# A change to a kernel

A Trainium2 kernel in raw Bass. Each change is traced through the code before it is run; then its result is given, and at the end why.

## The inputs

From the reference program:

~~~python
kernel_name = 'mk_sandwich_d2_jaxref_r8_24cd88'
~~~

The reference program's inputs, by name, type and shape:

~~~text
L0_attn_x: float32 [4, 512, 256]
L0_attn_w_qkv: float32 [6144, 256]
L0_attn_w_o: float32 [256, 2048]
L0_ffn_ln_w: float32 [256]
L0_ffn_ff_ln_w: float32 [256]
L0_ffn_wq: float32 [256, 2048]
L0_ffn_wk: float32 [256, 512]
L0_ffn_wv: float32 [256, 512]
L0_ffn_wo: float32 [2048, 256]
L0_ffn_wg: float32 [256, 16]
L0_ffn_w1: float32 [16, 256, 256]
L0_ffn_w3: float32 [16, 256, 256]
L0_ffn_w2: float32 [16, 256, 256]
L1_attn_ln_q_g: float32 [256]
L1_attn_ln_q_b: float32 [256]
L1_attn_Wq: float32 [256, 256]
L1_attn_bq: float32 [256]
L1_attn_ln_kv_g: float32 [256]
L1_attn_ln_kv_b: float32 [256]
L1_attn_Wkv: float32 [256, 512]
L1_attn_bkv: float32 [512]
L1_attn_ln_h_g: float32 [16]
L1_attn_ln_h_b: float32 [16]
L1_attn_Wo: float32 [256, 256]
L1_attn_bo: float32 [256]
L1_ffn_gate_w: float32 [16, 256]
L1_ffn_w_gate_up: float32 [16, 256, 352]
L1_ffn_w_down: float32 [16, 176, 256]
L1_ffn_shared_gate_up: float32 [256, 704]
L1_ffn_shared_down: float32 [352, 256]
~~~

## The kernel

This version passes the check below. Parts that the changes do not touch are left out, as marked.

~~~python
import numpy as np
from contextlib import ExitStack
import concourse.bass as bass
from concourse import mybir
F32 = mybir.dt.float32
F32R = mybir.dt.float32r
ALU = mybir.AluOpType
ACT = mybir.ActivationFunctionType
AX = mybir.AxisListType
ds = bass.ds
IOA = bass.IndirectOffsetOnAxis
I32 = mybir.dt.int32
U32 = mybir.dt.uint32
P = 128
BATCH, SEQ, DIM = 4, 512, 256
TOKENS = BATCH * SEQ
TILES = TOKENS // P
TB = SEQ // P
KD = DIM // P
EPS = 1e-5
A_HEADS, A_HD, WINDOW = 16, 128, 64
A_SPAN = P + WINDOW
A_SCALE = float(1.0 / np.sqrt(A_HD))
NEG = -1e30
EXPERTS, SHARED, TOP_K = 16, 2, 4
M0_HIDDEN, M1_HIDDEN = 256, 176
class Chain:
    def __init__(self, eng, sem):
        self.eng, self.sem, self.n, self.base = eng, sem, 0, 0
# ... lines 30 to 33 left out
    def wait(self, mark=None):
        self.eng.wait_ge(self.sem, self.n + self.base if mark is None else mark)
class Core:
# ... lines 37 to 39 left out
    def sb(self, name, shape, dt=F32):
        return self.ctx.enter_context(self.nc.sbuf_tensor(name, shape, dt))
    def sem(self, name):
        self.sems.append(self.nc.alloc_semaphore(name=name))
        return self.sems[-1]
    def free_semaphores(self):
# ... lines 46 to 52 stand in the diff
        def sb(name, shape, dt=F32):
            return st.enter_context(nc.sbuf_tensor(name, shape, dt))
# ... lines 55 to 65 stand in the diff
        pt = sb("a_pt", [P, TB, A_SPAN])
        ot = sb("a_ot", [P, 2, TOKENS])
        p_q, p_k, p_v = pb("p_q", [P, SEQ]), pb("p_k", [P, SEQ]), pb("p_v", [P, SEQ])
        p_s = pb("p_s", [P, 2, SEQ])
        p_t, p_t2 = pb("p_t", [P, SEQ]), pb("p_t2", [P, SEQ])
# ... lines 71 to 78 stand in the diff
        s_v = sem("a_s_v")
        s_sc = sem("a_s_sc")
        s_mx = sem("a_s_mx")
        s_exp = sem("a_s_exp")
# ... lines 83 to 91 left out
        s_d = sem("a_s_d")
        def on(eng, sem_, value):
            if not isinstance(value, int) or value > 0:
                eng.wait_ge(sem_, value)
# ... lines 96 to 121 stand in the diff
                if isinstance(i, int):
                    return 0 <= i * U + u - back < PAIRS * U
# ... lines 124 to 149 stand in the diff
                    on(pe, s_mx, n)
                    if out_of(u) is not None and alive(i, u, 3):
                        pe.wait_ge(s_ya, outs_before(i, u) + 1)
                    for t in range(TB):
                        lo = WINDOW if t == 0 else 0
                        mm = pe.matmul(scores[:, t // 2, t % 2, lo:A_SPAN], q_r[:, u % 2, t * P:(t + 1) * P],
                                       k_r[:, u % 2, t * P - WINDOW + lo:(t + 1) * P], start=True, stop=True)
                    mm.then_inc(s_sc, 1)
                def turn(i, u):
                    n, slot = i * U + u - 2, u % 2
                    pe.wait_ge(s_pn, n + 1)
                    on(pe, s_pto, n)
                    for t in range(TB):
                        pe.transpose(p_t[:, t * P:(t + 1) * P], s_m[:, slot, t, WINDOW:A_SPAN], c.ident[:, :])
                    for t in range(1, TB):
                        mm = pe.transpose(p_t2[0:WINDOW, t * P:(t + 1) * P], s_m[:, slot, t, 0:WINDOW], c.ident[:, :])
# ... lines 166 to 177 stand in the diff
                    n, b = i * U + u - 3, out_of(u)
                    done = outs_before(i, u)
                    on(pe, s_ya, done)
                    pe.wait_ge(s_wo, (i + (0 if u >= 3 else -1)) * 16 + 16)
                    pe.wait_ge(s_ot, n + 1)
                    pe.wait_ge(s_mx, n + 3 if alive(i, u, 0) else PAIRS * U)
                    for t in range(TB):
                        for slot in range(2):
                            tok = b * SEQ + t * P
                            mm = pe.matmul(yps[:, t // 2, t % 2, :], ot[:, slot, tok:tok + P], wo[:, slot, :],
                                           start=(slot == 0), stop=(slot == 1))
                    mm.then_inc(s_y, 1)
                def step(i, u):
                    if alive(i, u, 0):
                        qk(i, u, 0, p_q)
                        qk(i, u, 1, p_k)
                    if out_of(u) is not None and alive(i, u, 3):
# ... lines 195 to 201 stand in the diff
                    if alive(i, u, 0):
                        scores_of(i, u)
                passes(pe, step)
            @block.scalar
            def _(act):
                def turned(i, u):
                    n = i * U + u - 2
                    act.wait_ge(s_tr, n + 1)
                    on(act, s_ov, n)
                    act.activation(pt[:, :, 0:P], p_t[:, :].rearrange("p (t n) -> p t n", t=TB), ACT.Copy)
                    act.activation(pt[WINDOW:P, 0:TB - 1, P:A_SPAN],
                                   p_t2[0:WINDOW, P:].rearrange("p (t n) -> p t n", t=TB - 1)[:, :, 0:WINDOW],
# ... lines 214 to 222 stand in the diff
                    slot, b = v // BATCH, v % BATCH
                    act.wait_ge(s_ov, n + 1)
                    if slot == 0:
                        on(act, s_y, i * BATCH - BATCH + b + 1)
                    act.activation(ot[:, slot, b * SEQ:(b + 1) * SEQ], p_o[:, :], ACT.Copy).then_inc(s_ot, 1)
                def exp(i, u):
                    n = i * U + u
# ... lines 230 to 232 left out
                        x = act.activation(s_m[:, u % 2, t, lo:], s_m[:, u % 2, t, lo:], ACT.Exp, bias=nmx[:, u % 2, t:t + 1],
                                           scale=A_SCALE, accum_out=den[:, u % 2, t:t + 1])
                    x.then_inc(s_exp, 1)
# ... lines 236 to 253 stand in the diff
                    dve.tensor_tensor(prod[0:H, 2 * j + 1, :], bank[H:P, :], c.sinA[H:P, :], ALU.mult)
                    dve.tensor_tensor(prod[H:P, 2 * j + 1, :], bank[0:H, :], c.sinA[0:H, :], ALU.mult).then_inc(s_prod, 1)
                def mask(i, u):
                    n = i * U + u
                    dve.wait_ge(s_sc, n + 1)
                    on(dve, s_tr, n - 1)
# ... lines 260 to 267 left out
                def inverse(i, u):
                    n, slot = i * U + u - 1, (u - 1) % 2
                    dve.wait_ge(s_exp, n + 1)
                    on(dve, s_pn, n - 1)
                    dve.reciprocal(rden[:, slot, :], den[:, slot, :]).then_inc(s_rd, 1)
# ... lines 273 to 279 left out
                def step(i, u):
                    if alive(i, u, 0):
                        rope(i, u, 0, p_q)
                    if alive(i, u, 1):
                        inverse(i, u)
                    if alive(i, u, 0):
                        rope(i, u, 1, p_k)
                    if out_of(u) is not None and alive(i, u, 3):
                        add_y(i, u)
                    if alive(i, u, 0):
                        mask(i, u)
                dve.memset(c.Y[:, :, :], 0.0)
                dve.memset(s_m[:, :, 0, 0:WINDOW], 0.0)
                dve.memset(pt[0:WINDOW, :, P:A_SPAN], 0.0).then_inc(s_z, 1)
# ... lines 294 to 296 left out
            def _(pool):
                def rope(i, u, j, dst):
                    n = i * U + u
                    pool.wait_ge(s_prod, 2 * n + 1 + j)
                    on(pool, s_sc, n - 1)
                    pool.tensor_tensor(dst[:, u % 2, :], prod[:, 2 * j, :], prod[:, 2 * j + 1, :], ALU.add).then_inc(s_rope, 1)
                def normalise(i, u):
                    n, slot = i * U + u - 1, (u - 1) % 2
                    pool.wait_ge(s_rd, n + 1)
                    pool.tensor_tensor(s_m[:, slot, :, :], s_m[:, slot, :, :],
                                       rden[:, slot, :].rearrange("p (t o) -> p t o", o=1).to_broadcast([P, TB, A_SPAN]),
                                       ALU.mult).then_inc(s_pn, 1)
                def step(i, u):
                    if alive(i, u, 0):
                        rope(i, u, 0, q_r)
                    if alive(i, u, 1):
# ... lines 313 to 318 stand in the diff
def skewed(steps):
    for at in range(min(steps), GROUPS + max(steps)):
        for level in sorted(steps):
            if 0 <= at - level < GROUPS:
                steps[level](at - level)
def norm_stage(nc, c, name, x_dram=None, add=None, residual=True, post=None, outs=(), out_dram=None,
               fetch=None, store=None, keep=None, acc=None, gate=None,
               rows_in=None, base=False):
    with ExitStack() as st:
        def sb(n, shape, dt=F32):
            return st.enter_context(nc.sbuf_tensor(f"{name}_{n}", shape, dt))
        def sem(n):
            return c.sem(f"{name}_{n}")
# ... lines 332 to 335 left out
        sdy, sdx, sdn = sb("sdy", [P, TILES]), sb("sdx", [P, TILES]), sb("sdn", [P, TILES])
        rsy, rsx, rsn = sb("rsy", [P, TILES]), sb("rsx", [P, TILES]), sb("rsn", [P, TILES])
        p_t = [st.enter_context(nc.psum_tensor(f"{name}_pt{i}", [P, SEQ], F32)) for i in range(4)]
# ... lines 339 to 345 stand in the diff
        s_sum = [sem(f"sum_loaded{g}") for g in range(GROUPS)] if acc else None
        part = [c.Y if not base else sb("part0", [P, TILES, DIM]), sb("part1", [P, TILES, DIM])] if acc else None
        s_base, = sems(base, "base_added")
# ... lines 349 to 354 left out
        s_hi, = sems(split, "high_part")
# ... lines 356 to 362 left out
        with nc.Block() as block:
            @block.sync
            def _(sp):
                if x_dram is not None:
                    for g in range(GROUPS):
                        sp.dma_start(c.X[:, g * TB:(g + 1) * TB, :],
                                     x_dram[g].rearrange("(t p) d -> p t d", p=P)).then_inc(s_ld, 16)
                        sp.wait_ge(s_ld, 16 * (g + 1))
                if acc:
                    for g in range(GROUPS):
                        for dst, src in zip(part, acc):
                            sp.dma_start(dst[:, g * TB:(g + 1) * TB, :], rows_of(src, g)).then_inc(s_sum[g], 16)
# ... lines 375 to 389 left out
            def _(dve):
# ... lines 391 to 410 left out
                def scaled(src, mv, rs, ready, dst, done):
                    def do(g):
                        dve.wait_ge(ready, g + 1)
                        for t in tiles(g):
                            x = dve.tensor_scalar(dst(t), src[:, t, :], mv[:, t, 0:1], rs[:, t:t + 1],
                                                  ALU.subtract, ALU.mult)
                        x.then_inc(done, 1)
                    return do
# ... lines 419 to 425 stand in the diff
                                x = dve.scalar_tensor_tensor(lo[:, k, g * SEQ:(g + 1) * SEQ], p_t[2 * (g % 2) + k][:, :],
                                                             1.0 if scale is None else scale[:, k:k + 1],
                                                             hi[:, k, g * SEQ:(g + 1) * SEQ].bitcast(F32),
                                                             ALU.mult, ALU.subtract)
                            continue
                        for k in range(KD):
                            to, src = dst[:, k, g * SEQ:(g + 1) * SEQ], p_t[2 * (g % 2) + k][:, :]
# ... lines 433 to 439 left out
                steps = {}
# ... lines 441 to 445 left out
                if has_y:
                    if base:
                        steps[-1] = add_base
                    steps[0] = stats(c.Y, sty, s_sty, y_ready)
                    steps[1] = mean(sty, s_sty, mvy, s_mvy)
                    steps[3] = inverse(sdy, s_sdy, rsy, s_rsy)
                    steps[4] = scaled(c.Y, mvy, rsy, s_rsy, lambda t: c.Y[:, t, :], s_yn)
# ... lines 453 to 484 left out
            def _(act):
# ... lines 486 to 504 left out
                def rms_rows(g):
                    act.wait_ge(s_rsn, g + 1)
                    for t in tiles(g):
                        x = act.activation(src_rows(t), c.XN[:, t, :], ACT.Copy, scale=rsn[:, t:t + 1])
                    x.then_inc(s_rows, 1)
                def norm(g):
                    act.wait_ge(s_scr, TB * (g + 1))
                    a, b = g * TB, (g + 1) * TB
# ... lines 513 to 519 stand in the diff
                                                   ACT.Copy, scale=1.0 if scale is None else scale[:, k:k + 1])
                            x.then_inc(s_hi, 1)
                def store_rows(g):
                    act.wait_ge(s_rows if post else s_xn, g + 1)
# ... lines 524 to 529 stand in the diff
                    steps[2] = root(mvy, s_mvy, sdy, s_sdy)
                if has_xn:
                    steps[8] = root(mvx, s_mvx, sdx, s_sdx)
                if post == "rms":
                    steps[11], steps[12], steps[15] = squares, rms, rms_rows
                if post == "ln":
                    steps[11], steps[12] = squares, norm
                    steps[13] = root(mvn, s_mvn, sdn, s_sdn)
                skewed(steps)
            def logits(pe, g):
# ... lines 540 to 542 left out
                for t in tiles(g):
                    for k in range(KD):
                        x = pe.matmul(c.p_lg[:, t * EXPERTS:(t + 1) * EXPERTS], c.HT[:, k, t * P:(t + 1) * P], c.gw[:, k, :],
# ... lines 546 to 563 left out
B_HEADS, B_KV, B_HD = 32, 8, 64
B_PAIRS = B_KV // 2
B_REP = B_HEADS // B_KV
B_UNITS = B_PAIRS * B_REP
def attention1(nc, c, w_dram, wo_dram, cos_dram, sin_dram):
    ITEMS = 2 * TB
# ... lines 570 to 573 left out
    VLAG = CLAG + 1
    TOTAL = B_UNITS * ITEMS
    LOADS = {}
# ... lines 577 to 587 left out
    with ExitStack() as st:
        def sb(name, shape, dt=F32):
            return st.enter_context(nc.sbuf_tensor("b_" + name, shape, dt))
        def pb(name):
            return st.enter_context(nc.psum_tensor("b_" + name, [P, SEQ], F32))
        def sem(name):
            return c.sem("b_" + name)
# ... lines 595 to 599 left out
        v_s = sb("v", [P, TB, B_PAIRS * P])
# ... lines 601 to 606 left out
        pt = sb("pt", [P, 2, 2, TB, SEQ])
        ot_halves = (c.Y[:, :, :].rearrange("p (m a) d -> p m (a d)", a=2), sb("ot", [P, B_UNITS // 2, SEQ]))
        p_proj, p_s, p_t = [pb("pj0"), pb("pj1")], [pb("s0"), pb("s1")], [pb("t0"), pb("t1")]
        p_o, p_y = pb("o"), pb("y")
        p_s.append(p_y)
        s_w, s_z, s_h = sem("weights"), sem("zeros"), sem("h_copied")
        s_proj, s_prod, s_rope, s_kp = sem("projected"), sem("read"), sem("rotated"), sem("k_padded")
# ... lines 614 to 622 left out
        with nc.Block() as block:
            @block.sync
            def _(sp):
                sp.dma_start(w[:, :, :, :, :], w_dram).then_inc(s_w, 16)
                sp.dma_start(cos[:, :], cos_dram).then_inc(s_w, 16)
                sp.dma_start(sin[:, :], sin_dram).then_inc(s_w, 16)
                sp.dma_start(wo[:, :, :], wo_dram).then_inc(s_w, 16)
                sp.wait_ge(s_w, 64)
            @block.tensor
            def _(pe):
                def project(b, kind, m, part=None):
                    at = LOADS[kind, m]
                    bank = p_proj[at % 2]
                    if part != 1:
                        pe.wait_ge(s_prod, b * NPROJ + (at - 1 if at > 0 else 0))
# ... lines 638 to 644 left out
                    if part != 0:
                        x.then_inc(s_proj, 1)
# ... lines 647 to 678 left out
                pe.wait_ge(s_w, 64)
                pe.wait_ge(s_z, 1)
                with pe.Fori(0, BATCH) as b:
# ... lines 682 to 686 left out
                    for g in range(TOTAL + VLAG + TB):
# ... lines 688 to 697 left out
                        at = g - ITEMS - VLAG
# ... lines 699 to 708 left out
            def _(act):
# ... lines 710 to 716 left out
                def copy_out(b, m):
                    act.wait_ge(s_ov, b * B_UNITS + m + 1)
                    act.activation(ot(m, slice(0, SEQ)), p_o[:, :], ACT.Copy).then_inc(s_ot, 1)
                with act.Fori(0, BATCH) as b:
                    act.wait_ge(s_y, b * TB)
                    x = act.activation(h[:, :, :], c.HT[:, :, ds(b * SEQ, SEQ)], ACT.Copy).then_inc(s_h, 1)
                    pad(b, 0)
                    for g in range(TOTAL + CLAG):
                        if g >= CLAG and item(g - CLAG)[1] == 0:
# ... lines 726 to 729 left out
                            act.activation(pt[:, m % 2, 0, 0:t + 1, t * P:(t + 1) * P],
                                           p_t[(g - CLAG) % 2][:, 0:keys(t)].rearrange("p (k n) -> p k n", n=P),
                                           ACT.Copy).then_inc(s_pa, 1)
# ... lines 733 to 744 left out
            def _(dve):
                def read(b, kind, m, part=None):
                    at = LOADS[kind, m]
                    bank = p_proj[at % 2]
                    if part != 1:
                        dve.wait_ge(s_proj, b * NPROJ + at + 1)
                    if kind == "v":
                        dve.tensor_copy(v_s[:, m, :], bank[:, :]).then_inc(s_prod, 1)
# ... lines 753 to 755 left out
                    if part != 1:
                        dve.wait_ge(s_rope, b * NROPE + at - TB)
# ... lines 758 to 764 left out
                dve.wait_ge(s_w, 64)
# ... lines 766 to 803 left out
            def _(pool):
                def add(b, kind, m):
                    at = LOADS[kind, m] - TB
# ... lines 807 to 830 left out
TOP_K = 4
# ... lines 832 to 848 left out
def moe(nc, c, name, hidden, const_dram, rows_dram, acc_dram, fetch, s_wm, gain, grouped, shared_dram=None):
    HC = 2 * hidden
    WC = KD * HC + 2 * DIM
    HALF = hidden // 2
    with ExitStack() as st:
        def sb(n, shape, dt=F32):
            return st.enter_context(nc.sbuf_tensor(f"{name}_{n}", shape, dt))
        def sem(n):
            return c.sem(f"{name}_{n}")
# ... lines 858 to 882 left out
        CHUNK = LISTS // CHUNKS
# ... lines 884 to 912 left out
        bank = [c.p_lg] + [st.enter_context(nc.psum_tensor(f"{name}_p{i}", [P, SEQ], F32)) for i in range(1, 8)]
# ... lines 914 to 934 left out
        with nc.Block() as block:
            @block.sync
            def _(sp):
# ... lines 938 to 943 left out
                sp.dma_start(rows_dram[0:TOKENS, DIM:RCOLS].rearrange("(t p) e -> p t e", p=P), wt[:, :, :]).then_inc(s_gain, 16)
                sp.wait_ge(s_gain, 16)
            @block.tensor
            def _(pe):
# ... lines 948 to 955 left out
                def lists(i):
                    pe.wait_ge(s_la, i + 1)
                    pe.wait_ge(s_lb, i + 1)
                    for n in range(i * CHUNK, (i + 1) * CHUNK):
                        at = n % (2 * CHUNK)
# ... lines 961 to 971 left out
                def gate_up(j):
# ... lines 973 to 982 left out
                    at = None if own else weights_at(b)
                    for k in range(KD):
                        if own:
                            lhs, rhs = c.HT[:, k, b // 2 * P:(b // 2 + 1) * P], ws[:, b % 2, k * HC:(k + 1) * HC]
                        else:
                            lhs, rhs = x_t[:, b % 2, k, :], wm[:, ds(at + k * HC, HC)]
# ... lines 989 to 1028 left out
                at = {0: gate_up(0)}
# ... lines 1030 to 1044 left out
            def _(act):
# ... lines 1046 to 1048 left out
                def part_b(i, q):
                    at = (i % 2) * CHUNK + q * TOP_K
# ... lines 1051 to 1086 left out
                def copy_a(j):
# ... lines 1088 to 1090 left out
                    act.activation(a_t[0:HALF, j % 2, :, :].rearrange("p m n -> p (m n)"), p_a[j % 2][0:HALF, 0:2 * P],
                                   ACT.Copy).then_inc(s_at_own, 1)
                def copy_y(j):
# ... lines 1094 to 1101 left out
                    act.activation(out, p_y[group[j] % 2][:, 0:DIM], ACT.Copy).then_inc(s_ye, 1)
# ... lines 1103 to 1105 left out
                def routing(step):
                    if step == (3 if shared else 0):
                        act.wait_ge(s_dl, 1)
                        act.activation(ex[:, :, :], ex[:, :, :], ACT.Exp).then_inc(s_ex, 1)
                        act.activation(less[:, :], cst[:, M_TOK:M_TOK + TILES], ACT.Copy, scale=-1.0).then_inc(s_less, 1)
# ... lines 1111 to 1127 left out
                act.activation(ones[:, :], cst[:, M_SEG + 1:M_SEG + 2].to_broadcast([P, P]), ACT.Copy).then_inc(s_one, 1)
                act.activation(tri[:, :], cst[:, M_TRI:M_TRI + P], ACT.Copy).then_inc(s_one, 1)
# ... lines 1130 to 1149 left out
            def _(pool):
# ... lines 1151 to 1161 left out
                pool.tensor_tensor(ex[:, :, :], lg[:, :, :], top8[:, :, 0:1].to_broadcast(full), ALU.subtract).then_inc(s_dl, 1)
# ... lines 1163 to 1174 left out
                for i in range(SPACED):
                    pool.tensor_tensor(l_d[i], block_numbers(), block_of(CHUNKS - SPACED + i), ALU.subtract).then_inc(s_ld, 1)
# ... lines 1177 to 1193 left out
            def _(dve):
# ... lines 1195 to 1247 left out
                def positions():
# ... lines 1249 to 1252 left out
                    more = cmp[:, 0:EXPERTS * 15].rearrange("p (e j) -> p e j", e=EXPERTS)
# ... lines 1254 to 1363 left out
C_HEADS, C_HD = 16, 16
C_SLOT = 64
C_PAIRS = C_HEADS // 2
def attention2(nc, c, wq_dram, wkv_dram, wo_dram, bias_dram, bo_dram, gain_dram, cos_dram, sin_dram):
# ... lines 1368 to 1372 left out
    NP = N1 // 2
    GROUP = 8
    TURN = 3
# ... lines 1376 to 1378 left out
    QUADS = 3
    with ExitStack() as st:
        def sb(name, shape, dt=F32):
            return st.enter_context(nc.sbuf_tensor("c_" + name, shape, dt))
        def sem(name):
            return c.sem("c_" + name)
        first = st.enter_context(nc.psum_tensor("c_first", [P, 4, SEQ], F32))
        bank = [first[:, i, :] for i in range(4)]
        bank += [st.enter_context(nc.psum_tensor(f"c_bank{i}", [P, SEQ], F32)) for i in range(4, 8)]
# ... lines 1388 to 1402 left out
        v_s = sb("v", [P, TB, C_HEADS, 2 * C_HD])
        nm = sb("nm", [P, TB, C_HEADS])
        pt = sb("pt", [P, QUADS, 4, SEQ])
# ... lines 1406 to 1408 left out
        s_w, s_z, s_g, s_h = sem("weights"), sem("zeros"), sem("gains"), sem("h_copied")
        s_p, s_z0, s_scaled = sem("times_gain"), sem("first_zeros"), sem("scaled")
        s_tab, s_proj, s_qk, s_ab, s_r, s_sum = (sem(n) for n in ("tables", "proj", "qk", "products", "rotated", "sum"))
# ... lines 1412 to 1427 left out
        with nc.Block() as block:
            @block.sync
            def _(sp):
                for dst, src in ((wq[:, :, :], wq_dram), (wkv[:, :, :], wkv_dram), (wo[:, :, :], wo_dram),
# ... lines 1432 to 1435 left out
                    sp.dma_start(dst, src).then_inc(s_w, 16)
                sp.wait_ge(s_w, 128)
            @block.tensor
            def _(pe):
                def prep(b):
                    def proj(t):
# ... lines 1442 to 1449 left out
                        x.then_inc(s_proj, 1)
# ... lines 1451 to 1465 left out
                def passes(b):
# ... lines 1467 to 1469 left out
                    for step in range(STEPS):
                        if step >= GROUP and step % GROUP == TURN and step <= NP + TURN:
                            grp = step // GROUP - 1
                            slot = (step - max(step - NP, 0) + grp) % 2
# ... lines 1474 to 1480 left out
                        if f < NP:
                            grp, t, j = f // GROUP, f % GROUP // 2, f // GROUP * 2 + f % 2
                            slot = (f + turned_before(f)) % 2
# ... lines 1484 to 1542 left out
                pe.wait_ge(s_w, 128)
# ... lines 1544 to 1549 left out
            def _(act):
# ... lines 1551 to 1578 left out
                def passes(b):
                    for step in range(STEPS):
                        if step % GROUP == 0 and step and step <= NP:
                            grp = step // GROUP - 1
                            act.wait_ge(s_nm, b * NP + step)
                            act.activation(stack_q[:, :, 4 * grp:4 * grp + 4, 48:49].bitcast(F32R),
                                           nm[:, :, 4 * grp:4 * grp + 4].rearrange("p t (h o) -> p t h o", o=1),
                                           ACT.Copy).then_inc(s_nh, 1)
                        if step % GROUP == TURN and GROUP <= step <= NP + TURN:
                            grp = step // GROUP - 1
                            slot = (step - max(step - NP, 0) + grp) % 2
                            act.wait_ge(s_tr2, b * 4 + grp + 1)
                            act.activation(qt[:, 2 * grp:2 * grp + 2, :], first[:, 2 * slot:2 * slot + 2, :],
                                           ACT.Copy).then_inc(s_q2, 1)
                        g = step - SECOND
                        if 0 <= g < NP:
                            for n in (2 * g, 2 * g + 1):
# ... lines 1596 to 1598 left out
                                act.activation(pt[:, n // 4 % QUADS, n % 4, :], bank[4 + n % 3][:, :], ACT.Exp).then_inc(s_ex, 1)
                def finish(b):
                    def copied(t):
# ... lines 1602 to 1605 left out
                        act.activation(a_f[:, t % 2, :, :].rearrange("p k n -> p (k n)"), bank[4 + t % 2][:, 0:DIM],
                                       ACT.Copy).then_inc(s_af, 1)
                    tiles_of([(3, copied)])
                act.wait_ge(s_w, 128)
# ... lines 1610 to 1619 left out
            def _(dve):
                def prep(b):
# ... lines 1622 to 1627 left out
                    def products(t):
                        n = b * TB + t
                        dve.wait_ge(s_proj, n + 1)
# ... lines 1631 to 1673 left out
                def passes(b):
                    for step in range(STEPS):
                        f, grp = step, step // GROUP - 1
                        if f < NP:
                            t, j = f % GROUP // 2, f // GROUP * 2 + f % 2
                            slot = (f + max(0, (f - TURN) // GROUP)) % 2
# ... lines 1680 to 1682 left out
                        if step % GROUP == 1 and 0 <= grp < 4:
                            heads_ = slice(4 * grp, 4 * grp + 4)
                            dve.wait_ge(s_nh, b * 4 + grp + 1)
                            dve.tensor_tensor(stack_q[:, :, heads_, 49:50].bitcast(F32R),
                                              nm[:, :, heads_].rearrange("p t (h o) -> p t h o", o=1),
                                              stack_q[:, :, heads_, 48:49], ALU.subtract).then_inc(s_nl, 1)
                        m = step - SECOND - LAG
                        if m >= 0 and m % GROUP == GROUP - 1:
# ... lines 1691 to 1693 left out
                            dve.tensor_copy(o_s[:, grp, :], bank[7][:, :]).then_inc(s_oe, 1)
# ... lines 1695 to 1717 left out
                dve.memset(v_s[:, :, :, C_HD:], 1.0).then_inc(s_z0, 1)
# ... lines 1719 to 1721 left out
                dve.wait_ge(s_w, 128)
# ... lines 1723 to 1727 left out
            def _(pool):
# ... lines 1729 to 1732 left out
                def prep(b):
# ... lines 1734 to 1736 left out
                    def normed(t):
                        n = b * TB + t
                        x = qk[:, t, :].rearrange("p (i h n) -> p i h n", i=2, n=C_HD)
                        for step, (op, sig) in enumerate(((ALU.mult, s_p), (ALU.add, s_n))):
# ... lines 1741 to 1743 left out
                    def low(t):
                        n = b * TB + t
                        pool.wait_ge(s_hi, n + 1)
                        for i, (stack, at, place) in enumerate(((stack_q, t, 2), (stack_k, t % 2, 1))):
                            src = qk[:, t, i * DIM:(i + 1) * DIM].rearrange("p (h n) -> p h n", n=C_HD)
                            x = pool.tensor_tensor(stack[:, at, :, place * C_HD:(place + 1) * C_HD].bitcast(F32R), src,
                                                   stack[:, at, :, 0:C_HD], ALU.subtract)
# ... lines 1751 to 1754 left out
                copy_h(0)
                with pool.Fori(0, BATCH - 1) as b:
                    prep(b)
                    pool.wait_ge(s_proj, b * TB + TB)
# ... lines 1759 to 1765 stand in the diff
        c = Core(nc, st)
        rows0 = nc.dram_tensor("rows0", (ROWS, RCOLS), F32).ap()
        acc0 = [nc.dram_tensor(f"acc0_{i}", (ROWS, DIM), F32).ap() for i in range(2)]
        acc1 = [nc.dram_tensor(f"acc1_{i}", (ROWS, DIM), F32).ap() for i in range(2)]
# ... lines 1770 to 1775 left out
        def load(name, pairs, eps=False, apart=()):
            loaded = c.sem(name)
            with nc.Block() as block:
                @block.sync
                def _(sp):
                    for dst, src in pairs:
                        sp.dma_start(dst, src).then_inc(loaded, 16)
                    sp.wait_ge(loaded, 16 * len(pairs))
                    for dst, src in apart:
                        sp.dma_start(dst, src).then_inc(c.s_zero, 16)
# ... lines 1786 to 1788 left out
                        dve.memset(c.eps[:, :], EPS)
        with ExitStack() as raw:
            c.HT = raw.enter_context(nc.sbuf_tensor("HT", [P, KD, TOKENS], F32))
# ... lines 1792 to 1804 stand in the diff
                c.maskB = scope.enter_context(nc.sbuf_tensor("maskB", [P, SEQ], F32))
                c.rowsB = scope.enter_context(nc.sbuf_tensor("rowsB", [P, 2], F32))
                load("constants_b", ((c.maskB[:, :], b_mask), (c.rowsB[:, :], b_rows)))
                attention1(nc, c, b_w, b_wo, b_cos, b_sin)
                c.free_semaphores()
        with ExitStack() as split:
            c.HT = split.enter_context(nc.sbuf_tensor("HT0", [P, KD, TOKENS], F32))
            wc = KD * 2 * M0_HIDDEN + 2 * DIM
            c.WM = split.enter_context(nc.sbuf_tensor("WM0", [P, EXPERTS * wc], F32))
# ... lines 1814 to 1816 left out
            c.gw = split.enter_context(nc.sbuf_tensor("gate0", [P, KD, EXPERTS], F32))
            c.p_lg = split.enter_context(nc.psum_tensor("logits0", [P, SEQ], F32))
            c.s_lg, c.s_gw = c.sem("m0_logits"), c.sem("m0_gate_w")
            def fetch(sp, g):
                n = EXPERTS // GROUPS
                sp.dma_start(c.WM[:, g * n * wc:(g + 1) * n * wc].rearrange("p (e n) -> p e n", e=n),
                             m0_w[g * n:(g + 1) * n].rearrange("e p n -> p e n")).then_inc(s_wm[g], 16)
            norm_stage(nc, c, "n2", residual=False, post="rms", outs=((c.HT, ff_ln_w, None),), fetch=fetch, store=rows0,
                       keep=acc0[0], gate=m0_gate, rows_in=c.Y[:, :, :].rearrange("p (g t) d -> p g t d", g=GROUPS))
            moe(nc, c, "m0", M0_HIDDEN, m_const, rows0, acc0, fetch, s_wm, ff_ln_w, False)
            c.free_semaphores()
        with ExitStack() as two:
            c.HTq, c.HTkv = (two.enter_context(nc.sbuf_tensor(n, [P, KD, TOKENS], F32)) for n in ("HTq", "HTkv"))
            norm_stage(nc, c, "n3", add="acc", acc=acc0, post="ln", outs=((c.HTq, q_g, q_b), (c.HTkv, kv_g, kv_b)))
            attention2(nc, c, c_wq, c_wkv, c_wo, c_bias, c_bo, c_gain, c_cos, c_sin)
            c.free_semaphores()
        with ExitStack() as split:
            c.HT = split.enter_context(nc.sbuf_tensor("HT1", [P, KD, TOKENS], F32))
# ... lines 1835 to 1840 left out
            c.p_lg = split.enter_context(nc.psum_tensor("logits1", [P, SEQ], F32))
# ... lines 1842 to 1856 left out
def tables():
# ... lines 1858 to 1865 left out
    half = B_HD // 2
    inv = (f(1.0) / f(150000.0) ** (np.arange(half, dtype=f) / f(half))).astype(f)
    ang = (pos[:, None] * inv[None, :]).T
    b_cos = np.concatenate([np.cos(ang)] * 4, 0)
    b_sin = np.concatenate([np.sin(ang), np.sin(ang), -np.sin(ang), -np.sin(ang)], 0)
    key = np.arange(P)[None, :]
    b_mask = np.concatenate([np.zeros((P, SEQ - P), f), np.where(key <= query, 0, -NEG).astype(f)], 1)
    of_a = (np.arange(P) // half % 2 == 0).astype(f)
    b_rows = np.stack([of_a, 1 - of_a], 1)
    steps = np.linspace(0.0, 1.0, C_HD // 2, dtype=f)
    freq = ((f(8000.0 / 200.0) ** steps).astype(f) * f(200.0) / f(1000.0)).astype(f)
    freq = (f(200.0) * freq / f(1000.0)).astype(f)
    ang = (pos[:, None] * freq[None, :]).reshape(TB, P, -1).transpose(1, 0, 2)
# ... lines 1879 to 1884 left out
    m_const[:, M_DUMP] = TOKENS + 1 + np.arange(P)
    expert = np.arange(EXPERTS)
    before = (expert[None, :] < expert[:, None]).astype(f)[None]
    return {"ident": np.eye(P, dtype=f), "a_cos": a_cos, "a_sin": a_sin, "a_mask": a_mask, "b_cos": b_cos, "b_sin": b_sin,
            "b_mask": b_mask, "b_rows": b_rows, "c_cos": np.cos(ang), "c_sin": np.sin(ang), "before": before,
            "m_const": m_const, "zeros": np.zeros((ROWS, RCOLS), f)}
# ... lines 1891 to 1897 stand in the diff
        return np.concatenate([a[:, :h], b[:, :h], a[:, h:], b[:, h:]], 1)
    q = i["L0_ffn_wq"].reshape(DIM, B_HEADS, B_HD)
    k, v = (i[n].reshape(DIM, B_KV, B_HD) for n in ("L0_ffn_wk", "L0_ffn_wv"))
    pairs = []
    for p in range(B_PAIRS):
        a, b = 2 * p, 2 * p + 1
        cols = [interleave(k[:, a], k[:, b]), np.concatenate([v[:, a], v[:, b]], 1)]
        cols += [interleave(q[:, B_REP * a + j], q[:, B_REP * b + j]) for j in range(B_REP)]
        pairs.append(np.stack(cols))
    d["b_w"] = np.stack(pairs).reshape(B_PAIRS, 2 + B_REP, KD, P, P).transpose(3, 2, 0, 1, 4)
    d["b_wo"] = i["L0_ffn_wo"].reshape(B_PAIRS, 2, B_REP, B_HD, DIM).transpose(1, 3, 0, 2, 4).reshape(P, B_UNITS, DIM)
    w13 = np.concatenate([i["L0_ffn_w1"], i["L0_ffn_w3"]], 2).reshape(EXPERTS, KD, P, 2 * M0_HIDDEN)
    w2 = i["L0_ffn_w2"].reshape(EXPERTS, 2, P, DIM)
    d["m0_w"] = np.concatenate([w13[:, 0], w13[:, 1], w2[:, 0], w2[:, 1]], 2)
    d["m0_gate"] = half_rows(i["L0_ffn_wg"])
    d["c_wq"], d["c_wkv"], d["c_wo"] = (half_rows(i["L1_attn_" + n]) for n in ("Wq", "Wkv", "Wo"))
    d["c_bias"] = np.concatenate([i["L1_attn_bq"], i["L1_attn_bkv"]])[None]
    d["c_bo"] = i["L1_attn_bo"][None]
    d["c_gain"] = np.concatenate([i["L1_attn_ln_h_g"], i["L1_attn_ln_h_b"]])[None]
    n = M1_HIDDEN
    gu, sgu = i["L1_ffn_w_gate_up"], i["L1_ffn_shared_gate_up"]
    def experts(w13, w2):
        k = len(w2)
        w13 = w13.reshape(k, KD, P, 2 * n)
        room = np.zeros((k, P - n // 2, DIM), f)
        low, high = (np.concatenate([w2[:, m * (n // 2):(m + 1) * (n // 2)], room], 1) for m in range(2))
        return np.concatenate([w13[:, 0], w13[:, 1], low, high], 2)
    d["m1_w"] = experts(gu, i["L1_ffn_w_down"])
    halves = [np.concatenate([sgu[:, m * n:(m + 1) * n], sgu[:, (2 + m) * n:(3 + m) * n]], 1) for m in range(2)]
    d["m1_shared"] = experts(np.stack(halves), i["L1_ffn_shared_down"].reshape(2, n, DIM)).transpose(1, 0, 2)
    d["m1_gate"] = half_rows(i["L1_ffn_gate_w"].T)
# ... lines 1929 to 1935 stand in the diff
    import concourse.bacc as _bacc
    from concourse import mybir as _mybir
    from concourse.bass_utils import run_bass_kernel_spmd as _run
# ... lines 1939 to 1942 left out
    for name in _INS:
# ... lines 1944 to 1946 left out
    args.append(nc.dram_tensor("out_dram", (BATCH, SEQ, DIM), F32, kind="ExternalOutput").ap())
    sandwich(nc, *args)
    r = _run(nc, [arrays], core_ids=[0])
    return r.results[0]["out_dram"]
~~~

## The check

Each version is built for the chip and then run in the instruction-level simulator with its race detector on. The run must end, and the outputs must be finite and agree with the reference within bounds. A version can fail by a data race, a semaphore race, a deadlock, NaN or inf, wrong values, a read of memory that it has not written, or a refusal by the build. The simulator fills memory that was never written with NaN and refuses most reads of bytes that still belong to an earlier tile. The race detector takes semaphore waits and drains, with what follows from them, as order. Queue order serves between TensorE's matmuls and transposes, except in the row-tile case below; on another engine it does not order a compute instruction's write after an earlier compute instruction's read, whatever the distance. It also counts as data races, when nothing orders them, two engines on one PSUM bank and 32-partition quadrant, reads included; two matmuls from different row tiles of one tiling mode into one bank and quadrant; and two Pool instructions in which different Q7 cores both read or both write the same 16 partitions, the cores being counted from each operand's start partition. A wait on an engine's compute instruction covers its earlier compute instructions. Most reads of SBUF or PSUM bytes last written under another tensor's name are refused, padding included.

## Change 1, to the kernel above

~~~diff
--- before.py
+++ after.py
@@ -46,7 +46,7 @@
         self.nc.clear_and_free_semaphores(self.sems)
         self.nc.all_engine_barrier()
         self.sems = []
-def attention0(nc, c, w_dram, wo_dram):
+def attention0(nc, c, wa_dram, wb_dram, wo_dram):
     PAIRS = A_HEADS // 2
     U = 2 * BATCH
     with ExitStack() as st:
@@ -55,11 +55,12 @@
         def pb(name, shape, dt=F32):
             return st.enter_context(nc.psum_tensor(name, shape, dt))
         sem = c.sem
-        w = sb("a_w", [P, 2, KD, 3, P])
+        raw_a, raw_b = sb("a_wa", [P, KD, 4, P]), sb("a_wb", [P, KD, 2, P])
         wo = sb("a_wo", [P, 2, DIM])
         q_r = sb("a_q", [P, 2, SEQ])
         k_r = sb("a_k", [P, 2, SEQ])
-        v_s = sb("a_v", [P, 4, TB, A_HD])
+        w_a, w_b = sb("a_wa_parts", [P, 2, KD, 4, P], F32R), sb("a_wb_parts", [P, 2, KD, 2, P], F32R)
+        v_s = sb("a_v", [P, 2, BATCH, TB, A_HD])
         prod = sb("a_prod", [P, 4, SEQ])
         s_m = sb("a_s", [P, 2, TB, A_SPAN])
         mx, nmx, den, rden = (sb("a_" + n, [P, 2, TB]) for n in ("mx", "nmx", "den", "rden"))
@@ -71,8 +72,9 @@
         p_o = pb("p_o", [P, SEQ])
         scores = p_s[:, :, 0:2 * A_SPAN].rearrange("p a (b n) -> p a b n", b=2)
         yps = p_s[:, :, :].rearrange("p a (b n) -> p a b n", b=2)
-        s_w = [sem("a_s_w_even"), sem("a_s_w_odd")]
+        s_wa, s_wb = sem("a_s_wa"), sem("a_s_wb")
         s_wo = sem("a_s_wo")
+        s_hi_a, s_lo_a, s_hi_b, s_lo_b = sem("a_s_wa_high"), sem("a_s_wa_low"), sem("a_s_wb_high"), sem("a_s_wb_low")
         s_proj = sem("a_s_proj")
         s_rope = sem("a_s_rope")
         s_prod = sem("a_s_prod")
@@ -96,26 +98,30 @@
         with nc.Block() as block:
             @block.sync
             def _(sp):
-                def load_w(h, slot):
-                    sp.dma_start(w[:, slot, :, :, :], w_dram[ds(h, 1)].rearrange("o p k j n -> (o p) k j n")).then_inc(s_w[slot], 16)
+                def load_a(i):
+                    sp.dma_start(raw_a[:, :, :, :], wa_dram[ds(i, 1)].rearrange("o p k j n -> (o p) k j n")).then_inc(s_wa, 16)
+                def load_b(i):
+                    sp.dma_start(raw_b[:, :, :, :], wb_dram[ds(i, 1)].rearrange("o p k j n -> (o p) k j n")).then_inc(s_wb, 16)
                 def load_wo(h):
                     sp.dma_start(wo[:, :, :], wo_dram[ds(h, 2)].rearrange("o p n -> p o n")).then_inc(s_wo, 16)
-                load_w(0, 0)
-                load_w(1, 1)
+                load_a(0)
+                load_b(0)
                 load_wo(0)
                 with sp.Fori(1, PAIRS) as i:
-                    sp.wait_ge(s_proj, i * (3 * U) - 3 * BATCH)
-                    load_w(i * 2, 0)
-                    sp.wait_ge(s_proj, i * (3 * U))
-                    load_w(i * 2 + 1, 1)
+                    sp.wait_ge(s_lo_a, i)
+                    load_a(i)
+                    sp.wait_ge(s_lo_b, i)
+                    load_b(i)
                     sp.wait_ge(s_y, i * BATCH)
                     load_wo(i * 2)
             def passes(eng, step):
                 for u in range(U):
                     step(0, u)
-                with eng.Fori(1, PAIRS) as i:
+                with eng.Fori(1, PAIRS - 1) as i:
                     for u in range(U):
                         step(i, u)
+                for u in range(U):
+                    step(PAIRS - 1, u)
                 for u in range(3):
                     step(PAIRS, u)
             def alive(i, u, back):
@@ -124,26 +130,37 @@
                 return True
             def out_of(u):
                 return (u - 3) % U - BATCH if (u - 3) % U >= BATCH else None
+            def projected(i, u):
+                return i * (3 * U) + (4 * u if u < BATCH else 2 * u + 2 * BATCH)
+            def more(i):
+                return not isinstance(i, int) or i + 1 < PAIRS
             def outs_before(i, u):
                 return i * BATCH + min(u, 3) - 3
             @block.tensor
             def _(pe):
+                def three(out, lhs, rhs, k):
+                    for n, (a, b) in enumerate(((0, 0), (0, 1), (1, 0))):
+                        mm = pe.matmul(out, lhs(a), rhs(b), start=(k == 0 and n == 0), stop=(k == KD - 1 and n == 2))
+                    return mm
                 def qk(i, u, j, bank):
-                    n, slot, b = i * U + u, u // BATCH, u % BATCH
-                    on(pe, s_w[slot], i * 16 + 16)
+                    n, b = i * U + u, u % BATCH
+                    w = w_a if u < BATCH else w_b
+                    if j == 0 and b == 0:
+                        pe.wait_ge(s_lo_a if u < BATCH else s_lo_b, i + 1)
                     on(pe, s_prod, 2 * n - 1 + j)
                     for k in range(KD):
-                        mm = pe.matmul(bank[:, :], w[:, slot, k, j, :], c.HT[:, k, b * SEQ:(b + 1) * SEQ],
-                                       start=(k == 0), stop=(k == KD - 1))
+                        mm = three(bank[:, :], lambda a: w[:, a, k, j, :], lambda a: c.HTp[a][:, k, b * SEQ:(b + 1) * SEQ], k)
                     mm.then_inc(s_proj, 1)
                 def v(i, u):
-                    n, slot, b = i * U + u, u // BATCH, u % BATCH
-                    on(pe, s_v, n)
-                    for t in range(TB):
-                        for k in range(KD):
-                            mm = pe.matmul(p_v[:, t * P:(t + 1) * P], c.HT[:, k, b * SEQ + t * P:b * SEQ + (t + 1) * P],
-                                           w[:, slot, k, 2, :], start=(k == 0), stop=(k == KD - 1))
-                    mm.then_inc(s_proj, 1)
+                    b = u
+                    for half in range(2):
+                        on(pe, s_v, i * U + 2 * b + half)
+                        for t in range(2):
+                            at = b * SEQ + (2 * half + t) * P
+                            for k in range(KD):
+                                mm = three(p_v[:, t * 2 * P:(t + 1) * 2 * P], lambda a: c.HTp[a][:, k, at:at + P],
+                                           lambda a: w_a[:, a, k, 2:4, :], k)
+                        mm.then_inc(s_proj, 1)
                 def scores_of(i, u):
                     n = i * U + u
                     pe.wait_ge(s_rope, 2 * n + 2)
@@ -166,12 +183,13 @@
                     mm.then_inc(s_tr, 1)
                 def values(i, u):
                     n = i * U + u - 2
-                    pe.wait_ge(s_v, n + 1)
+                    slot, b = (u - 2) % U // BATCH, (u - 2) % BATCH
+                    pe.wait_ge(s_v, i * U + 2 * b + 2 - (U if u < 2 else 0))
                     on(pe, s_ot, n)
                     pe.wait_ge(s_pto, n + 1)
                     for t in range(TB):
                         width = P if t == TB - 1 else A_SPAN
-                        mm = pe.matmul(p_o[:, t * P:t * P + width], v_s[:, (u - 2) % 4, t, :], pt[:, t, 0:width],
+                        mm = pe.matmul(p_o[:, t * P:t * P + width], v_s[:, slot, b, t, :], pt[:, t, 0:width],
                                        start=(t == 0), stop=(t == TB - 1), skip_group_check=True)
                     mm.then_inc(s_ov, 1)
                 def out_proj(i, u):
@@ -195,7 +213,7 @@
                         out_proj(i, u)
                     if alive(i, u, 2):
                         turn(i, u)
-                    if alive(i, u, 0):
+                    if alive(i, u, 0) and u < BATCH:
                         v(i, u)
                     if alive(i, u, 2):
                         values(i, u)
@@ -214,9 +232,19 @@
                                    ACT.Copy).then_inc(s_pto, 1)
                 def copy_v(i, u):
                     n = i * U + u
-                    act.wait_ge(s_proj, 3 * n + 3)
                     on(act, s_ov, n - 3)
-                    act.activation(v_s[:, u % 4, :, :].rearrange("p t n -> p (t n)"), p_v[:, :], ACT.Copy).then_inc(s_v, 1)
+                    for half in range(2):
+                        act.wait_ge(s_proj, projected(i, u) + 3 + half)
+                        act.activation(v_s[:, :, u, 2 * half:2 * half + 2, :],
+                                       p_v[:, :].rearrange("p (t h n) -> p h t n", t=2, h=2), ACT.Copy).then_inc(s_v, 1)
+                def high_a(i):
+                    act.wait_ge(s_wa, i * 16 + 16)
+                    on(act, s_proj, i * (3 * U) - 2 * BATCH)
+                    act.activation(w_a[:, 0, :, :, :], raw_a[:, :, :, :], ACT.Copy).then_inc(s_hi_a, 1)
+                def high_b(i):
+                    act.wait_ge(s_wb, i * 16 + 16)
+                    on(act, s_proj, i * (3 * U))
+                    act.activation(w_b[:, 0, :, :, :], raw_b[:, :, :, :], ACT.Copy).then_inc(s_hi_b, 1)
                 def copy_out(i, u):
                     n = i * U + u - 2
                     v = (u - 2) % U
@@ -236,18 +264,24 @@
                 def step(i, u):
                     if alive(i, u, 2):
                         turned(i, u)
-                    if alive(i, u, 0):
+                    if alive(i, u, 0) and u < BATCH:
                         copy_v(i, u)
                     if alive(i, u, 2):
                         copy_out(i, u)
                     if alive(i, u, 0):
                         exp(i, u)
+                    if u == 5 and more(i):
+                        high_a(i + 1)
+                    if u == 1 and alive(i, u, 0) and (not isinstance(i, int) or i > 0):
+                        high_b(i)
+                high_a(0)
+                high_b(0)
                 passes(act, step)
             @block.vector
             def _(dve):
                 def rope(i, u, j, bank):
                     n = i * U + u
-                    dve.wait_ge(s_proj, 3 * n + 1 + j)
+                    dve.wait_ge(s_proj, projected(i, u) + 1 + j)
                     on(dve, s_rope, 2 * n - 1 + j)
                     dve.tensor_tensor(prod[:, 2 * j, :], bank[:, :], c.cosA[:, :], ALU.mult)
                     H = P // 2
@@ -313,6 +347,20 @@
                         normalise(i, u)
                     if alive(i, u, 0):
                         rope(i, u, 1, k_r)
+                    if u == 5 and more(i):
+                        low_a(i + 1)
+                    if u == 1 and alive(i, u, 0) and (not isinstance(i, int) or i > 0):
+                        low_b(i)
+                def low_a(i):
+                    pool.wait_ge(s_hi_a, i + 1)
+                    pool.tensor_tensor(w_a[:, 1, :, :, :], raw_a[:, :, :, :], w_a[:, 0, :, :, :].bitcast(F32),
+                                       ALU.subtract).then_inc(s_lo_a, 1)
+                def low_b(i):
+                    pool.wait_ge(s_hi_b, i + 1)
+                    pool.tensor_tensor(w_b[:, 1, :, :, :], raw_b[:, :, :, :], w_b[:, 0, :, :, :].bitcast(F32),
+                                       ALU.subtract).then_inc(s_lo_b, 1)
+                low_a(0)
+                low_b(0)
                 pool.wait_ge(s_z, 1)
                 passes(pool, step)
 GROUPS = TILES // TB
@@ -339,7 +387,7 @@
         final = out_dram is not None
         has_y = residual and x_dram is None
         has_xn = residual and not final
-        split = any(isinstance(o[0], tuple) for o in outs)
+        split = any(isinstance(o[0], list) for o in outs)
         def sems(used, *names):
             return [sem(n) if used else None for n in names]
         s_ld, = sems(x_dram is not None, "loaded")
@@ -419,7 +467,7 @@
                 def copy_out(g):
                     dve.wait_ge(s_tr, g + 1)
                     for dst, scale, shift in outs:
-                        if isinstance(dst, tuple):
+                        if isinstance(dst, list):
                             dve.wait_ge(s_hi, g + 1)
                             hi, lo = dst
                             for k in range(KD):
@@ -513,7 +561,7 @@
                     act.activation(c.NORM[:, a:b], c.NORM2[:, a:b], ACT.Sqrt).then_inc(s_sq, 1)
                 def high_part(g):
                     for dst, scale, shift in outs:
-                        if isinstance(dst, tuple):
+                        if isinstance(dst, list):
                             act.wait_ge(s_tr, g + 1)
                             for k in range(KD):
                                 x = act.activation(dst[0][:, k, g * SEQ:(g + 1) * SEQ], p_t[2 * (g % 2) + k][:, :],
@@ -524,6 +572,8 @@
                     src = rows[:, g, :, :] if post else c.XN[:, g * TB:(g + 1) * TB, :]
                     act.dma_start(rows_of(store, g), src).then_inc(c.s_stored, 16)
                 steps = {}
+                if split:
+                    steps[16] = high_part
                 if store is not None:
                     steps[17] = store_rows
                 if has_y:
@@ -1759,7 +1809,7 @@
                     copy_h(b + 1)
                 prep(BATCH - 1)
         nc.disable_value_cache = False
-def sandwich(nc, x, a_w, a_wo, b_w, b_wo, b_cos, b_sin, m0_w, m0_gate, c_wq, c_wkv, c_wo, c_bias, c_bo, c_gain,
+def sandwich(nc, x, a_wa, a_wb, a_wo, b_w, b_wo, b_cos, b_sin, m0_w, m0_gate, c_wq, c_wkv, c_wo, c_bias, c_bo, c_gain,
              c_cos, c_sin, m1_w, m1_shared, m1_gate, ident, a_cos, a_sin, a_mask, b_mask, b_rows, before, scales, m_const, zeros,
              out):
     with ExitStack() as st:
@@ -1792,13 +1842,14 @@
             with ExitStack() as scope:
                 c.cosA, c.sinA = (scope.enter_context(nc.sbuf_tensor(n, [P, SEQ], F32)) for n in ("cosA", "sinA"))
                 c.maskA = scope.enter_context(nc.sbuf_tensor("maskA", [P, A_SPAN], F32))
+                c.HTp = [scope.enter_context(nc.sbuf_tensor(f"HT_part{i}", [P, KD, TOKENS], F32R)) for i in range(2)]
                 load("constants_a", ((c.ident[:, :], ident), (c.cosA[:, :], a_cos), (c.sinA[:, :], a_sin),
                                      (c.maskA[:, :], a_mask), (c.scales[:, :, :], scales)), eps=True,
                      apart=((acc0[1], zeros[:, 0:DIM]), (acc0[0][TOKENS:ROWS], zeros[TOKENS:ROWS, 0:DIM]),
                             (rows0[TOKENS:ROWS], zeros[TOKENS:ROWS]), (acc1[0], zeros[:, 0:DIM]),
                             (acc1[1], zeros[:, 0:DIM])))
-                norm_stage(nc, c, "n0", x_dram=x, outs=((c.HT, None, None),))
-                attention0(nc, c, a_w, a_wo)
+                norm_stage(nc, c, "n0", x_dram=x, outs=((c.HTp, None, None),))
+                attention0(nc, c, a_wa, a_wb, a_wo)
                 c.free_semaphores()
             norm_stage(nc, c, "n1", post="rms", outs=((c.HT, ln_w, None),))
             with ExitStack() as scope:
@@ -1891,7 +1942,9 @@
 def layout(i):
     f = np.float32
     d = {"x": i["L0_attn_x"]}
-    d["a_w"] = i["L0_attn_w_qkv"].reshape(3, A_HEADS, A_HD, KD, P).transpose(1, 4, 3, 0, 2)
+    qkv = i["L0_attn_w_qkv"].reshape(3, A_HEADS // 2, 2, A_HD, KD, P).transpose(1, 5, 4, 2, 0, 3)
+    d["a_wa"] = np.concatenate([qkv[:, :, :, 0, 0:2], qkv[:, :, :, :, 2]], 3)
+    d["a_wb"] = qkv[:, :, :, 1, 0:2]
     d["a_wo"] = i["L0_attn_w_o"].T.reshape(A_HEADS, A_HD, DIM)
     def interleave(a, b):
         h = B_HD // 2
@@ -1929,7 +1982,7 @@
     vectors = ("L0_ffn_ln_w", "L0_ffn_ff_ln_w", "L1_attn_ln_q_g", "L1_attn_ln_q_b", "L1_attn_ln_kv_g", "L1_attn_ln_kv_b")
     d["scales"] = np.stack([i[v].reshape(KD, P) for v in vectors]).transpose(2, 0, 1)
     return d
-_INS = ["x", "a_w", "a_wo", "b_w", "b_wo", "b_cos", "b_sin", "m0_w", "m0_gate", "c_wq", "c_wkv", "c_wo", "c_bias",
+_INS = ["x", "a_wa", "a_wb", "a_wo", "b_w", "b_wo", "b_cos", "b_sin", "m0_w", "m0_gate", "c_wq", "c_wkv", "c_wo", "c_bias",
         "c_bo", "c_gain", "c_cos", "c_sin", "m1_w", "m1_shared", "m1_gate", "ident", "a_cos", "a_sin", "a_mask", "b_mask",
         "b_rows", "before", "scales", "m_const", "zeros"]
 def kernel(**inputs):
~~~

### Trace

1. The diff, in order.
 - `attention0` takes `wa_dram`, `wb_dram`.
 - SBUF: `w` is replaced by `raw_a`, `raw_b` (F32) and `w_a`, `w_b` (F32R, high and low parts). `v_s` becomes `[P, 2, BATCH, TB, A_HD]`.
 - Semaphores: `s_w` pair is replaced by `s_wa`, `s_wb`, plus `s_hi_a`, `s_lo_a`, `s_hi_b`, `s_lo_b`.
 - SP: `load_a`, `load_b`, gated by `s_lo_a`, `s_lo_b`.
 - `passes`: loop over 1..6, pair 7 unrolled. New `projected`, `more`.
 - PE: `three`; `qk` and `v` on F32R parts; `v` only for u < 4, in two halves in `p_v`; `values` has new wait and index.
 - ACT: `copy_v` in halves, `high_a`, `high_b`. DVE: `rope` wait. Pool: `low_a`, `low_b`.
 - `norm_stage`: tuple test becomes list; `steps[16] = high_part`.
 - `sandwich`: `c.HTp`, n0 writes it. `layout` and `_INS`: new arrays.

2. Space. Attention0 per partition: raw 4096+2048, wo 2048, q and k 8192, w_a 8192, w_b 4096, v_s 16384, prod 8192, s_m 6144, pt 3072, ot 16384, the four small tensors 128: 78976. Scope: cos/sin 4096, mask 768, HTp 32768: 37632. HT 16384. Sum 132992. X, Y and XN at 16384 each would give 182144. Against about 208 KiB = 212992 this leaves about 30 KB; the rest of `Core` is left out, but no printed tensor there is large.

3. Count of `s_proj`. For u<4 PE gives two from `qk` and two from `v`; for u>=4 two. Per pair 16+8=24=3*U. `projected`: u=3 gives 12, u=4 gives 2*4+8=16, u=7 gives 22. PE issues both `qk` before `v`, so DVE's +1+j and ACT's +3+half name the right increments. Matmuls complete in program order, so the count stands for completion.

4. `v` and `p_v`. Each half writes columns 0..511 (two tiles of 256). `on(pe, s_v, i * U + 2 * b + half)`: (0,0) half 0 skips, half 1 waits 1; (1,0) half 0 waits 8, which is all eight copies of pair 0. PE never writes the bank while ACT reads it. The group for t=0 ends before `start` of t=1, so clearing written-bits of the bank loses nothing.
 Does the wait of half 1 inside one step deadlock? ACT reaches `copy_v(u)` after `exp(u-1)`, which rests on DVE's mask(u-1) and on PE's scores(u-1) and out_proj(u-1), both issued earlier on PE, and after `turned(u)`, whose `turn(u)` precedes `v(u)`. `on(act, s_ov, n - 3)` needs fewer values than PE has issued (n-2). It closes.

5. `v_s` layout. The moving operand `w_a[:, a, k, 2:4, :]` streams head 0 then head 1, so the bank is (t h n). ACT rearranges to `p h t n`, shape [P,2,2,128], equal to `v_s[:, :, u, 2 * half:2 * half + 2, :]`. The matmul has a 2-D output of 256 and a 3-D moving operand of 2x128: the element counts agree and each is within one bank. Whether the builder compares ranks is not printed.

6. `values` wait. u=2: unit 0, b=0, 8i+2. u=6: unit 4, slot 1, b=0, again 8i+2, copied already. u=0: unit 6 of the previous pair, slot 1, b=2, 8i+6-8 = 8(i-1)+6. u=1: 8(i-1)+8. All right.
 Overwrite: copy at n=8i+u replaces V of units n-8 and n-4. `s_ov` >= n-3 covers unit n-4 and all before it. At (1,3): n=11, count 8, unit 7 done. It holds exactly.

7. Weight pipeline, part a. `high_a(i+1)` at (i,5) waits `s_wa` (i+1)*16+16 and `s_proj` (i+1)*24-8 = 24i+16, the last `v` of pair i. So both parts of `w_a` are free, and Pool inherits that through `s_hi_a`. SP's `load_a(i)` waits `s_lo_a` >= i, which follows both readers of `raw_a`, since Pool waited on ACT's read. PE waits `s_lo_a` i+1 at b==0, j==0; its later matmuls follow that wait.

8. Part b. `high_b(i)` at (i,1) waits `s_proj` 24i, that is qk(i-1,7), the last reader of `w_b`. It is needed at u=4: `s_lo_b` i+1. Pair 7: `alive(7,1,0)` true, i>0, done. `step(8,1)`: not alive, skipped. `more(7)` false; `high_a` runs for 0..7.

9. Deadlock through SP? SP pass i ends at `s_y` >= 4i, met by out_proj at (i,2). `load_a(i+1)` follows, needed at (i,5). `load_b(i)` needs low_b(i-1), done at (i-1,1), and SP's previous pass ends at (i-1,2), before (i,1). Pool at (i,5) waits for ACT after exp(i,5); mask(5) needs scores(5), which need Pool's two ropes, issued ahead of `low_a` in that step. No cycle. SP's loop bound differs from the others, but each engine owns its `Fori`.

10. Orders lost with the removed `v`/`copy_v` at u>=4. `p_t` is guarded by `s_pto`, `p_o` by `s_ot`, `p_s` by `s_mx` and `s_ya`, pt by `s_ov`, `q_r`/`k_r` by `s_sc`, prod by `s_rope`, s_m by `s_tr`. `ot` slot 1 inherits the earlier slot-0 wait on `s_y` by the same engine. Each reuse has its own wait or an inherited one, so none leaned on `s_v`.
 `s_wa`, `s_wb`: the next DMA is issued only after Pool, hence after ACT's wait, so one transfer per semaphore is in flight, as the Trainium skill's DMA page asks.

11. Unrolled pair 7. Integer i works with `on` and `alive`; `values(8,2)` has n=64, not below 64, skipped. out_proj in (8,0..2) asks `s_wo` 7*16+16=128, given by eight loads.

12. `norm_stage`. `split` is true only for a list; `c.HTp` is one. ACT `high_part(g)` waits `s_tr` g+1, reads banks 2*(g%2)+k, writes the high part, increments `s_hi`. DVE waits `s_hi` g+1 before reading the same banks, so no two engines meet there. PE's reuse of a bank waits presumably on DVE's copy, which follows ACT's read; that wait is left out. ACT's roots fall at 8..11, high parts at 16..19, so no root stands behind a high part. DVE's level for `copy_out` is left out; it must follow the scaling of XN, by which time ACT's inputs for the roots are issued or nearly so.
 Both parts cover all k and groups before attention0 reads them. `c.HT` is now unwritten there, and n1 writes it before attention1.

13. Operands. F32R outputs are written by ACT, DVE and Pool; matmuls take F32R on both sides. Pool touches SBUF only, with at most three free dims. Its subtract spans all partitions with the same Q7 cores. DVE's `lo` has one PSUM input.

14. Values. hi*hi + hi*lo + lo*hi drops only low*low. `start` is at k=0,n=0 and `stop` at k=1,n=2. The lambdas are called inside the same k. `layout`: the transpose gives [pair,p,k,h,j,n]; wa is q0,k0,v0,v1, wb is q1,k1. Units u<4 use `w_a` (head 0), u>=4 `w_b` (head 1), matching slot 0/1 in `v_s` and `wo`.

15. No fault found. Riskiest access is ACT overwriting `v_s` for the next pair while slot 1 is still to be used; `on(act, s_ov, n - 3)` closes it. Remaining risk sits in the builder's shape rules and in left-out norm-stage levels. The forecast is a pass.

Verdict before the run: it passes the check (chance of passing: 84 in 100).

### Result

The version passed the check. It also gave the right result on a Trainium2 chip.

## Why change 1 passed

A near version deadlocked:

~~~text
DeadlockException: Deadlock detected!
simulate(): machine quiescent with 23 timeline(s) still parked — deadlock:
  core 0 I-162: parked on SemWait { wait: SyncWait { sync_type: semaphore, id: 110, ant_name: Some("n0_high_part"), wait_mode: sem_ge_imm, wait_value: Some(1), wait_reg: None }, receive_overhead_ns: 7 }
  core 0 I-210: parked on SemWait { wait: SyncWait { sync_type: semaphore, id: 109, ant_name: Some("n0_copied"), wait_mode: sem_ge_imm, wait_value: Some(1), wait_reg: None }, receive_overhead_ns: 29 }
[cut]
~~~

From that version to this one:

~~~diff
--- before.py
+++ after.py
@@ -573,4 +573,6 @@
                     act.dma_start(rows_of(store, g), src).then_inc(c.s_stored, 16)
                 steps = {}
+                if split:
+                    steps[16] = high_part
                 if store is not None:
                     steps[17] = store_rows
~~~

The split added to n0 breaks most easily at a handshake across two engines. In `outs=((c.HTp, None, None),)` the entry's `c.HTp` is a list, so `split` is true. DVE's `copy_out(g)` then runs `dve.wait_ge(s_hi, g + 1)` before it subtracts `hi` from the PSUM bank. The only printed increment of `s_hi` is `x.then_inc(s_hi, 1)` in ACT's `high_part`. Defining that function issues nothing; only an entry in `steps`, walked by `skewed(steps)`, calls it.

The near version lacks exactly `if split:` and `steps[16] = high_part`. Its message shows a timeline parked on `n0_high_part` with value 1, which matches DVE's wait at g=0. Another is parked on `n0_copied` with value 1. That is likely PE, which would reuse the banks `2 * (g % 2) + k` at g=2 once group 0 is copied; its line is left out.

In this version the four groups give four increments, at values 16 to 19 of `at` in `skewed`, behind the roots at 8 to 11. The same wait keeps ACT and DVE off one PSUM bank, since ACT's read precedes DVE's. The rule, that a wait needs an increment actually issued, comes from the code and the message. In attention0, the new counts (`projected`, `s_v`, `s_lo_a`, `s_lo_b`) agree with the increments when recounted.

The trace in hindsight. The forecast was right. Step 12 decided it: it follows `high_part` to `s_hi` and places it at 16 to 19, the registration the near version lacks. Step 15 nevertheless names the `v_s` overwrite as riskiest; that closure is sound: at n=11, `s_ov` >= 8 covers units 3 and 7.

Step 9 is false in one case: "load_b(i) needs low_b(i-1), done at (i-1,1)". For i=1 it is `low_b(0)`, issued before `passes`; no cycle follows.

Steps 2, 5 and 12 rested on left-out lines: the `Core` tensors, the builder's rank rules, and DVE's `copy_out` level with PE's bank wait. The result settles that space sufficed, the operands were accepted and those orders held in the check. The chip run gave the right result.

To carry over. When a flag adds a wait on one engine, check that the function with the matching increment is entered in the other engine's step table under that same flag, at a level behind the work it depends on.
